# A change to a kernel

A Trainium2 kernel in Tile. Each change is traced through the code before it is run; then its result is given, and at the end why.

## The inputs

From the reference program:

~~~python
kernel_name = 'mk_adaln_ffn_d1_seqx_r2_fff9f0'
~~~

The reference program's inputs, by name, type and shape:

~~~text
x: float32 [4, 1024, 512]
cond_256: float32 [4, 128]
L0_cond_q_right: float32 [4, 128]
L0_cond_spectral_gate: float32 [1, 1, 1, 128]
L0_ffn_gate_w: float32 [8, 512]
L0_ffn_fc1_w: float32 [8, 2048, 512]
L0_ffn_fc1_b: float32 [8, 1, 2048]
L0_ffn_fc2_w: float32 [8, 2048, 512]
L0_ffn_fc2_b: float32 [8, 1, 512]
~~~

## The kernel

This version passes the check below. Parts that the changes do not touch are left out, as marked.

~~~python
from contextlib import ExitStack
import concourse.bass as bass
import concourse.tile as tile
from concourse import mybir
from concourse.ap import dram_disjoint_views
from concourse.masks import make_identity, make_upper_triangular
from concourse._compat import with_exitstack
F32 = mybir.dt.float32
BF16 = mybir.dt.bfloat16
F16 = mybir.dt.float16
I32 = mybir.dt.int32
AF = mybir.ActivationFunctionType
ALU = mybir.AluOpType
AX = mybir.AxisListType
PSUM = bass.MemoryType.PSUM
P = 128
D = 512
NJ = 4
E = 8
K = 2
H = 2048
N = 4096
NT = N // P
CAP = K * (N // E)
NS = E * CAP // P
HALF = 512
PER = HALF // P
NG = 4
HG = H // NG
HB = HG // 2
NHC = H // P
DB = D // 2
EPS = 1e-8
CW = 32
QT = P // CW
SIGN_L = ((1, -1, -1, -1), (1, 1, -1, 1), (1, 1, 1, -1), (1, -1, 1, 1))
SIGN_R = ((1, 1, 1, 1), (-1, 1, -1, 1), (-1, 1, 1, -1), (-1, -1, 1, 1))
@with_exitstack
def kernel_body(
    ctx: ExitStack,
    tc: tile.TileContext,
    x: bass.AP,
# ... lines 43 to 50 left out
):
    nc = tc.nc
    V = nc.vector
    const = ctx.enter_context(tc.tile_pool(name="const", bufs=1))
    wpool = ctx.enter_context(tc.tile_pool(name="wpool", bufs=2))
    wsum = ctx.enter_context(tc.tile_pool(name="wsum", bufs=1))
    dram = ctx.enter_context(tc.tile_pool(name="dram", bufs=1, space=bass.MemoryType.DRAM))
    choice = dram.tile([N, 4], F32, name="choice")
    q_sb = const.tile([P, 33 + NJ * E], F32, name="q_sb")
    gw_sb = q_sb[:, 33:].rearrange("p (i e) -> p i e", e=E)
    b1_sb = const.tile([P, E, NHC], F32, name="b1_sb")
    nc.sync.dma_start(q_sb, small)
    nc.scalar.dma_start(b1_sb, b1)
    ident = const.tile([P, P], F32, name="ident")
    picked = const.tile([P, NT, 4], F32, name="picked")
    M = const.tile([P, NJ, NJ], F32, name="M")
    slot_tok = const.tile([P, NS], I32, name="slot_tok")
    slot_add = const.tile([P, NS], I32, name="slot_add")
    slot_cho = const.tile([P, NS], I32, name="slot_cho")
    def load_w1(k):
        e, g = divmod(k, NG)
        w = wpool.tile([P, 2, 2, 2, HB], F32, tag="w1", name=f"w1_{k}")
        nc.sync.dma_start(w, w1[e, g])
        return w
    def load_w2(k):
        e, g = divmod(k, NG)
        w = wpool.tile([P, 2, 2, D], F32, tag="w2", name=f"w2_{k}")
        nc.sync.dma_start(
            w, w2[e, g * HG : (g + 1) * HG, :].rearrange("(a c p) d -> p a c d", p=P, c=2)
        )
        return w
    def sums(pool, tag, k, shape, b11, b12, b21, b22, minus=False):
        t = [pool.tile(shape, F32, tag=f"{tag}{i}", name=f"{tag}{i}_{k}") for i in range(4)]
        G = nc.gpsimd
        steps = [
            lambda: G.tensor_tensor(t[0], b12, b11, ALU.subtract),
            lambda: G.tensor_tensor(t[1], b22, t[0], ALU.subtract),
            lambda: G.tensor_tensor(t[2], *((b12, b22) if minus else (b22, b12)), ALU.subtract),
            lambda: G.tensor_tensor(t[3], b21, t[1], ALU.subtract),
        ]
        return [b11, b21, b22, t[3], t[0], t[1], t[2]], steps
    def left1(k, w):
        s = [wsum.tile([P, 2, HB], F32, tag=f"s{i}", name=f"s{i}_{k}") for i in range(4)]
        G = nc.gpsimd
        steps = [
            lambda: G.tensor_tensor(s[0], w[:, 1, 0], w[:, 1, 1], ALU.add),
            lambda: G.tensor_tensor(s[1], s[0], w[:, 0, 0], ALU.subtract),
            lambda: G.tensor_tensor(s[2], w[:, 0, 0], w[:, 1, 0], ALU.subtract),
            lambda: G.tensor_tensor(s[3], w[:, 0, 1], s[1], ALU.subtract),
        ]
        return [w[:, 0, 0], w[:, 0, 1], s[3], w[:, 1, 1], s[0], s[1], s[2]], steps
    HS = HALF // 2
    def left_sub(k, n, block):
        G = nc.gpsimd
        t = wsum.tile([P, 4, P], F32, tag=f"sub{n}", name=f"sub{n}_{k}")
        def b(m, c):
            return block[:, c, m * P : (m + 1) * P]
        steps = [
            lambda: G.tensor_tensor(t[:, 0], b(1, 0), b(1, 1), ALU.add),
            lambda: G.tensor_tensor(t[:, 1], t[:, 0], b(0, 0), ALU.subtract),
            lambda: G.tensor_tensor(t[:, 2], b(0, 0), b(1, 0), ALU.subtract),
            lambda: G.tensor_tensor(t[:, 3], b(0, 1), t[:, 1], ALU.subtract),
        ]
        return [b(0, 0), b(0, 1), t[:, 3], b(1, 1), t[:, 0], t[:, 1], t[:, 2]], steps
    def right_sub(pool, e, n, block):
        t = pool.tile([P, 4, HS], F32, tag=f"xsub{n}", name=f"xsub{n}_{e}")
        def b(c, h):
            return block[:, c, h * HS : (h + 1) * HS]
        steps = [
            lambda: V.tensor_tensor(t[:, 0], b(0, 1), b(0, 0), ALU.subtract),
            lambda: V.tensor_tensor(t[:, 1], b(1, 1), t[:, 0], ALU.subtract),
            lambda: V.tensor_tensor(t[:, 2], b(1, 1), b(0, 1), ALU.subtract),
            lambda: V.tensor_tensor(t[:, 3], b(1, 0), t[:, 1], ALU.subtract),
        ]
        return [b(0, 0), b(1, 0), b(1, 1), t[:, 3], t[:, 0], t[:, 1], t[:, 2]], steps
    def right2(k, w):
        return sums(
            wsum,
            "t",
            k,
            [P, 2, DB],
            w[:, 0, :, :DB],
            w[:, 0, :, DB:],
            w[:, 1, :, :DB],
            w[:, 1, :, DB:],
            minus=True,
        )
    KE = K * E
    TG = 16
    GROUPS = NT // TG
    TC = 8
    BIG = 1.5 * 2.0**23
    PT = CAP // P
    WIDE = 40.0
    with ExitStack() as rctx:
        rctx.enter_context(tc.manual_schedule())
        rp = rctx.enter_context(tc.tile_pool(name="rp", bufs=1))
        xp = rctx.enter_context(tc.tile_pool(name="xp", bufs=GROUPS * NJ))
        gp = rctx.enter_context(tc.tile_pool(name="gp", bufs=2))
        oh = rctx.enter_context(tc.tile_pool(name="oh", bufs=2))
        rps = rctx.enter_context(tc.tile_pool(name="rps", bufs=2, space=PSUM))
        tps = rctx.enter_context(tc.tile_pool(name="tps", bufs=1, space=PSUM))
        def bank(pool, tag, n=""):
            return pool.tile([P, 512], F32, tag=tag, name=f"{tag}{n}")
        xb = {}
        for g in range(GROUPS):
            for j in range(NJ):
                xb[g, j] = xp.tile([P, QT, TG * CW], F32, tag="xb", name=f"xb{g}_{j}")
                nc.sync.dma_start(xb[g, j], xt[g, j])
        w1_next, w2_next = load_w1(0), load_w2(0)
        sign = rp.tile([P, 2, NJ, NJ], F32, name="sign")
# ... lines 162 to 167 left out
        eps = rp.tile([P, 1], F32, name="eps")
        V.memset(eps, EPS)
        PK = 2
        Gw = rp.tile([P, PK, NJ, CW], F32, name="Gw")
        V.memset(Gw, 0.0)
        make_identity(nc, ident)
        upper = rp.tile([P, P], BF16, name="upper")
        make_upper_triangular(nc, upper, 1.0, diag=False)
        ones = rp.tile([P, P], BF16, name="ones")
        nc.gpsimd.memset(ones, 1.0)
        def iota(shape, pattern, base, mult, name):
            i = rp.tile(shape, I32, name=name + "_i")
            nc.gpsimd.iota(i, pattern=pattern, base=base, channel_multiplier=mult)
            return i
        MID = N // 2
        TILES = [P, E, PT]
# ... lines 184 to 195 left out
        SUM = 4
        PAD = TG - SUM
        cnt = [
            [rp.tile([P, PAD + TG + 1, KE], BF16, name=f"cnt{g}_{i}") for i in range(3)]
# ... lines 200 to 205 left out
        ss = rp.tile([P, 2], F32, name="ss")
        sq = rp.tile([P, 2, NJ], F32, name="sq")
        for s in range(2):
            nc.scalar.activation(sq[:, s], q4[:, s, 0, :], AF.Square, accum_out=ss[:, s : s + 1])
        rt = rp.tile([P, 2], F32, name="rt")
        nc.scalar.activation(rt, ss, AF.Sqrt, bias=eps)
        LR = rp.tile([P, 2, NJ, NJ], F32, name="LR")
        V.tensor_tensor(LR, q4, sign, ALU.mult)
        CUBE = [P, NJ, NJ, NJ]
        prod = rp.tile(CUBE, F32, name="prod")
# ... lines 216 to 222 left out
        GC = [P, NJ, E, NJ]
        gprod = rp.tile(GC, F32, name="gprod")
# ... lines 225 to 230 left out
        G = rp.tile([P, NJ, E], F32, name="G")
        V.tensor_reduce(G, gprod, AX.X, ALU.add)
        rr = rp.tile([P, 2], F32, name="rr")
        V.reciprocal(rr, rt)
        rt2 = rp.tile([P, 2], F32, name="rt2")
# ... lines 236 to 238 left out
        norm = rp.tile([P, 1], F32, name="norm")
# ... lines 240 to 243 left out
        rev = rp.tile([P, E], F32, name="rev")
        V.tensor_copy(rev, rev_i)
        mid = (P - 1) / 2
        lane = rp.tile([P, P, TC, K], F16, name="lane")
        tile_no = rp.tile([P, E, PT, TC, K], F16, name="tile_no")
        for k in range(K):
            lane_f = rp.tile([P, P], F32, name=f"lane_f{k}")
# ... lines 251 to 258 left out
            tile_f = rp.tile(TILES, F32, name=f"tile_f{k}")
# ... lines 260 to 266 left out
        tok_f = rp.tile([P, NT], F32, name="tok_f")
        V.tensor_copy(tok_f, tok_i)
        tok_no = rp.tile([P, NT, K], F16, name="tok_no")
        V.tensor_copy(tok_no, tok_f.unsqueeze(2).to_broadcast([P, NT, K]))
        place = rp.tile([P, PT], F32, name="place")
# ... lines 272 to 275 left out
        second = rp.tile([P, NT], F32, name="second")
        rank_first = rp.tile([P, NT, K], F32, name="rank_first")
        tok_ps = bank(tps, "tok_ps")[:, : K * NS].rearrange("p (k s) -> p k s", k=K)
        BK = TG // PK
# ... lines 280 to 293 left out
        def turned(g):
            t = gp.tile([P, BK, CW], F32, tag="lt", name=f"lts{g}")
            V.transpose(t.rearrange("p t w -> p (t w)"), lt_ps[g])
            lg[g] = t[:, :, : PK * E].rearrange("p b (s e) -> p s b e", s=PK)
        def choose(g):
            ts = slice(g * TG, (g + 1) * TG)
            mask = cnt[g][0][:, PAD : PAD + TG].rearrange("p t (k e) -> p t k e", k=K)
            def over_e(a):
                return a.unsqueeze(2).to_broadcast(T8)
            mx = gp.tile([P, TG], F32, tag="mx", name=f"mx{g}")
            V.tensor_reduce(mx.rearrange("p (s b) -> p s b", s=PK), lg[g], AX.X, ALU.max)
            d = gp.tile(T8, F32, tag="d", name=f"d{g}")
# ... lines 306 to 313 left out
            ex = gp.tile(T8, F32, tag="ex", name=f"ex{g}")
            nc.scalar.activation(ex, d, AF.Exp)
            q = gp.tile(T8, F32, tag="q", name=f"q{g}")
            V.scalar_tensor_tensor(q, d, 0.0, revb, ALU.is_equal, ALU.mult)
            for k in range(K):
# ... lines 319 to 321 left out
                if k == 0:
                    V.scalar_tensor_tensor(ex, mask[:, :, 0, :], -2.0, ex, ALU.mult, ALU.add)
                    V.tensor_reduce(second[:, ts], ex, AX.X, ALU.max)
                    q = gp.tile(T8, F32, tag="q", name=f"q1{g}")
# ... lines 326 to 352 left out
        def places(g):
            each = [P, TG, K]
            r = gp.tile([P, TG, KE], F32, tag="r", name=f"r{g}")
# ... lines 356 to 358 left out
            loc = gp.tile(each, F32, tag="loc", name=f"loc{g}")
            V.tensor_reduce(loc, r.rearrange("p t (k e) -> p t k e", k=K), AX.X, ALU.add)
            h = gp.tile(each, F32, tag="h", name=f"h{g}")
            V.tensor_scalar(h, loc, 1.0 / P, BIG, ALU.mult, ALU.add)
            V.tensor_scalar(h, h, BIG, None, ALU.subtract)
            lo = gp.tile(each, F16, tag="lo", name=f"lo{g}")
            hi = gp.tile(each, F16, tag="hi", name=f"hi{g}")
# ... lines 366 to 370 left out
        A, W = {}, {}
        def one_hots(g, c, hi, lo, parts=1, by_tile=True):
# ... lines 373 to 377 left out
            B = oh.tile(of_tile, F16, tag="B", name=f"B{g}_{c}")
            W[g, c] = oh.tile(of_tile, F16, tag="W", name=f"W{g}_{c}")
            A[g, c] = oh.tile([P, P, TC * K], F16, tag="A", name=f"A{g}_{c}")
            V.tensor_tensor(B, tile_no, hi.unsqueeze(1).to_broadcast(of_tile), ALU.is_equal)
            if by_tile:
                for t in range(TC):
# ... lines 384 to 387 left out
                    )
            else:
                V.tensor_tensor(W[g, c], B, tok.unsqueeze(1).to_broadcast(of_tile), ALU.mult)
            n = TC * K // parts
            for i in range(parts):
                part = slice(i * n, (i + 1) * n)
                V.tensor_tensor(
                    A[g, c][:, :, part],
                    lane[:, :, part],
                    lo[:, part].unsqueeze(1).to_broadcast([P, P, n]),
                    ALU.is_equal,
                )
        def tokens(g, c):
            for t in range(TC):
                for k in range(K):
                    nc.tensor.matmul(
                        tok_ps[:, k, :],
                        lhsT=A[g, c][:, :, t * K + k],
                        rhs=W[g, c][:, :, t * K + k],
                        start=g == 0 and c == 0 and t == 0 and k == 0,
                        stop=g == GROUPS - 1 and c == TG // TC - 1 and t == TC - 1,
                        skip_group_check=True,
                    )
        last = GROUPS - 1
# ... lines 412 to 426 left out
        total = rp.tile([P, KE], F32, name="total")
# ... lines 428 to 431 left out
        SE = [P, E, PT]
        placed = place.unsqueeze(1).to_broadcast(SE)
        left = [rp.tile(SE, F32, name=f"left{k}") for k in range(K)]
        has = rp.tile([P, K, E, PT], F32, name="has")
        any_ = rp.tile(SE, F32, name="any")
        has0 = has[:, 0]
        def of_e(k):
            return total[:, k * E : (k + 1) * E].unsqueeze(2).to_broadcast(SE)
        Q = nc.gpsimd
        Q.tensor_tensor(left[0], of_e(0), placed, ALU.subtract)
        Q.tensor_scalar(has0, left[0], 0.5, None, ALU.is_ge)
        Q.tensor_scalar(has[:, 1], has0, -1.0, 1.0, ALU.mult, ALU.add)
        Q.tensor_tensor(left[1], of_e(1), placed, ALU.add)
        Q.tensor_scalar(left[1], left[1], CAP - 0.5, None, ALU.is_ge)
        Q.tensor_tensor(any_, has0, left[1], ALU.add)
        Q.tensor_scalar(any_, any_, 0.5, -float(N), ALU.is_ge, ALU.mult)
        at = places(last)
        one_hots(last, 0, *at, parts=2)
        tokens(last, 0)
        one_hots(last, 1, *at, parts=2, by_tile=False)
        tokens(last, 1)
        any_ = any_.rearrange("p e s -> p (e s)")
        tok = rp.tile([P, K, NS], F32, name="tok")
        V.tensor_tensor(tok, tok_ps, has.rearrange("p k e s -> p k (e s)"), ALU.mult)
        tokf = rp.tile([P, NS], F32, name="tokf")
# ... lines 457 to 459 left out
        den = rp.tile([P, NT], F32, name="den")
        V.tensor_scalar(den, second, 1.0, None, ALU.add)
        V.reciprocal(picked[:, :, 0], den)
        V.tensor_tensor(picked[:, :, 1], second, picked[:, :, 0], ALU.mult)
        V.tensor_copy(picked[:, :, 2:], rank_first)
        t = rp.tile([P, NS], F32, name="t")
        V.tensor_scalar(t, tokf, -(P - 1) / 2, 1.0 / P, ALU.add, ALU.mult)
        V.tensor_scalar(t, t, BIG, None, ALU.add)
        V.tensor_scalar(t, t, BIG, None, ALU.subtract)
        u = rp.tile([P, NS], F32, name="u")
        V.scalar_tensor_tensor(u, t, -float(P), tokf, ALU.mult, ALU.add)
        V.scalar_tensor_tensor(u, u, float(NT), t, ALU.mult, ALU.add)
        V.tensor_copy(slot_cho, u)
    hp = ctx.enter_context(tc.tile_pool(name="hp", bufs=1))
    vp = ctx.enter_context(tc.tile_pool(name="vp", bufs=1))
    xdp = ctx.enter_context(tc.tile_pool(name="xdp", bufs=2))
    xtp = ctx.enter_context(tc.tile_pool(name="xtp", bufs=1))
    xgp = ctx.enter_context(tc.tile_pool(name="xgp", bufs=1))
    op = ctx.enter_context(tc.tile_pool(name="op", bufs=1))
    ap = ctx.enter_context(tc.tile_pool(name="ap", bufs=1))
    sp = ctx.enter_context(tc.tile_pool(name="sp", bufs=2))
    ps_x = ctx.enter_context(tc.tile_pool(name="ps_x", bufs=1, space=PSUM))
    ps_1 = ctx.enter_context(tc.tile_pool(name="ps_1", bufs=4, space=PSUM))
    ps_2 = ctx.enter_context(tc.tile_pool(name="ps_2", bufs=3, space=PSUM))
    SLOTS = CAP // P
    LEFT, RIGHT = slice(0, DB), slice(DB, D)
    STORED = (0, 1, 4, 5, 2, 3, 6, 7)
    NK = E * NG
    LAG = 2
    slots_of = [xgp.tile([P, PER, D], F32, name=f"rows{half}") for half in range(2)]
    def gather(e, st, src, at):
        t = slots_of[at // PER][:, at % PER]
        s = e * SLOTS + st
        nc.gpsimd.indirect_dma_start(
            out=t,
            out_offset=None,
            in_=src,
            in_offset=bass.IndirectOffsetOnAxis(ap=slot_tok[:, s : s + 1], axis=0),
        )
        return t
    def bank1(name):
        return ps_1.tile([P, HALF], F32, tag="p1", name=name)
    beside = [hp.tile([P, 4, 2, HALF], F32, name=f"beside{i}") for i in range(2)]
    unused = [hp.tile([P, 2, HALF], F32, name=f"hidden{i}") for i in range(3)]
    stored, turned_of = {}, {}
    out_of = dram_disjoint_views(out, SLOTS)
    class Rows:
        def __init__(self, e):
            self.e = e
            self.c = sp.tile([P, SLOTS, 4], F32, tag="c", name=f"c_{e}")
            self.w = sp.tile([P, SLOTS], F32, tag="w", name=f"w_{e}")
            self.rows = [None] * SLOTS
        def gather_choice(self, st):
            s = self.e * SLOTS + st
            nc.gpsimd.indirect_dma_start(
                out=self.c[:, st, :],
                out_offset=None,
                in_=choice,
                in_offset=bass.IndirectOffsetOnAxis(ap=slot_cho[:, s : s + 1], axis=0),
            )
        def gather_rows(self, st):
            assert self.e == E - 1 or STORED.index(st) in turned_of[self.e + 1]
            self.rows[st] = gather(self.e, st, out, STORED.index(st))
        def weights(self):
            mine = sp.tile([P, SLOTS, K], F32, tag="mine", name=f"mine_{self.e}")
            V.tensor_scalar(mine, self.c[:, :, K:], float(E - self.e), None, ALU.is_equal)
            V.tensor_tensor(mine, mine, self.c[:, :, :K], ALU.mult)
            V.tensor_reduce(self.w, mine, AX.X, ALU.add)
        def weigh(self, st, acc, columns=slice(0, D)):
            r = self.rows[st][:, columns]
            V.scalar_tensor_tensor(r, acc, self.w[:, st : st + 1], r, ALU.mult, ALU.add)
        def scatter(self, st):
            s = self.e * SLOTS + st
            stored.setdefault(self.e, set()).add(st)
            nc.gpsimd.indirect_dma_start(
                out=out_of[st],
                out_offset=bass.IndirectOffsetOnAxis(ap=slot_add[:, s : s + 1], axis=0),
                in_=self.rows[st],
                in_offset=None,
                bounds_check=N - 1,
                oob_is_err=False,
            )
        def store(self, st, acc):
            if self.e == E - 1:
                self.weigh(st, acc)
                self.scatter(st)
                return
            nc.scalar.activation(acc, acc, AF.Copy, scale=self.w[:, st : st + 1])
            r = self.rows[st]
            nc.gpsimd.tensor_tensor(r, acc, r, ALU.add)
            self.scatter(st)
    class Slots:
        def __init__(self, e):
            self.e = e
            self.a = xdp.tile([P, NJ, HALF], F32, tag="xa", name=f"xa_{e}")
            self.c = xtp.tile([P, 2, HALF], F32, tag="xc", name=f"xc_{e}")
            self.b = xdp.tile([P, 2, HALF], F32, tag="xb", name=f"xb_{e}")
            self.rotated = 0
        def gather(self, half):
            for st in range(half * PER, (half + 1) * PER):
                gather(self.e, st, x, st)
        def gather_ahead(self, t, half, st):
            s = self.e * SLOTS + half * PER + st
            nc.gpsimd.indirect_dma_start(
                out=t,
                out_offset=None,
                in_=xq,
                in_offset=bass.IndirectOffsetOnAxis(ap=slot_tok[:, s : s + 1], axis=0),
            )
        def exchange(self, t, half, at, b):
            assert self.e == 1 or all(
                STORED[half * PER + st] in stored[self.e - 2] for st in range(at, at + t.shape[1])
            )
            for q in range(QT):
                nc.sync.dma_start(
                    slots_of[half][
                        q * CW : (q + 1) * CW, at : at + t.shape[1], b * P : (b + 1) * P
                    ],
                    t[b * CW : (b + 1) * CW, :, q * P : (q + 1) * P],
                )
        def arrive(self, half, part):
            n = PER if half == 0 else 2
            t = self.a if half == 0 else self.b
            at = part // 2 * n
            if part % 2 == 0:
                return [
                    lambda st=st: self.gather_ahead(t[:, st], half, at + st) for st in range(n)
                ]
            return [lambda b=b: self.exchange(t, half, at, b) for b in range(QT)]
        def turn_squares(self, half, j, t):
            V.transpose(
                t.rearrange("p (a w) -> p a w", w=CW),
                slots_of[half].rearrange("p s (q j w) -> p j (s q) w", q=QT, j=NJ)[:, j],
            )
            if j == NJ - 1:
                for st in range(PER):
                    turned_of.setdefault(self.e, set()).add(half * PER + st)
        def steps(self, half):
            bank = {}
            def squares(j):
                bank[j] = self.bank(half, j, ps_x, "xps")
                self.turn_squares(half, j, bank[j])
# ... lines 602 to 609 left out
        def of(self, half, i):
            return self.a[:, i] if half == 0 else (self.c[:, i] if i < 2 else self.b[:, i - 2])
        def bank(self, half, j, pool, tag):
            return pool.tile([P, HALF], F32, tag=tag, name=f"xps_{self.e}_{half}_{j}")
        def transpose(self, half, j, st, t):
            nc.tensor.transpose(
                t[:, st * P : (st + 1) * P], slots_of[half][:, st, j * P : (j + 1) * P], ident
            )
        def add(self, half, i, j, t):
            self.rotated += i == NJ - 1
            self.weighted(self.of(half, i), i, j, t)
        def weighted(self, to, i, j, t):
            if j == 0:
                nc.scalar.activation(to, t, AF.Copy, scale=M[:, i, 0:1])
            else:
                V.scalar_tensor_tensor(to, t, M[:, i, j : j + 1], to, ALU.mult, ALU.add)
        def factors(self):
            return sums(
                xtp,
                "x",
                self.e,
                [P, 2, HALF],
                self.a[:, :2],
                self.c,
                self.a[:, 2:],
                self.b,
            )
# ... lines 637 to 639 left out
    def turn(n=1):
        for _ in range(n):
            if background:
                background.pop(0)()
        if fetches:
            fetches.pop(0)()
    def product2(out, st0, factors, n, first, tiles=range(2)):
        for m in tiles:
            for c in range(2):
                nc.tensor.matmul(
                    out[m] if isinstance(out, list) else out[:, m],
                    lhsT=factors[0][n][:, c, (st0 + m) * P : (st0 + m + 1) * P],
                    rhs=factors[1][n][:, c, :],
                    start=first and c == 0 and (m == 0 or isinstance(out, list)),
                    stop=c == 1,
                    skip_group_check=True,
                )
        if st0 + 2 == PER and 1 in tiles and n in (2, 4, 5):
            unused.append(factors[0][n])
            if n == 2 and waiting:
                background.insert(0, waiting.pop())
    waiting = []
    def chain(k):
        h11, h22, h21, r12 = (beside[k % 2][:, i] for i in range(4))
        s1, s2 = unused.pop(0), unused.pop(0)
        hidden[k] = [h11, h21, None, h22, s1, s2, r12]
        def last():
            hidden[k][2] = s4 = unused.pop(0)
            V.tensor_tensor(s4, h21, s2, ALU.subtract)
        background[:0] = [
            lambda: V.scalar_tensor_tensor(s1, r12, 0.0, h22, ALU.max, ALU.add),
            lambda: V.tensor_tensor(s2, s1, h11, ALU.subtract),
            lambda: V.scalar_tensor_tensor(r12, r12, 0.0, h11, ALU.max, ALU.subtract),
        ]
        (waiting if k else background).append(last)
    hidden = {}
    def relu(h):
        nc.scalar.activation(h, h, AF.Relu)
    def within(out, subs, n, i, first=False):
        nc.tensor.matmul(
            out,
            lhsT=subs[0][n][i],
            rhs=subs[1][n][i],
            start=first,
            stop=True,
            skip_group_check=True,
        )
    def layer1(k, factors, subs):
        e, g = divmod(k, NG)
        lo, hi = (b1_sb[:, e, g * 4 + 2 * a : g * 4 + 2 * a + 2] for a in range(2))
        h = beside[k % 2]
        h11, h22, h21, r12 = (h[:, i] for i in range(4))
        A, B = slice(0, HS), slice(HS, HALF)
        a = [bank1(f"a{m}_{k}") for m in range(2)]
        def half(out, m, n, first):
            for c in range(2):
                nc.tensor.matmul(
                    out,
                    lhsT=factors[0][n][:, c, m * P : (m + 1) * P],
                    rhs=factors[1][n][:, c, :],
                    start=first and c == 0,
                    stop=c == 1,
                    skip_group_check=True,
                )
        for m in range(2):
            half(a[m], m, 0, True)
            nc.scalar.activation(h11[:, m], a[m], AF.Identity, bias=lo[:, m : m + 1])
            yield
        for m in range(2):
            half(a[m], m, 5, False)
            nc.scalar.activation(r12[:, m], a[m], AF.Identity, bias=lo[:, m : m + 1])
            if m == 1:
                nc.scalar.activation(h21[:, m], a[m], AF.Identity, bias=hi[:, m : m + 1])
            yield
        def singles(bank, n, first=False):
            within(bank[:, A], subs, n, 1, first)
            within(bank[:, B], subs, n, 2)
        def both(bank, n, o, i, first=False):
            within(bank[:, A], subs, n, i, first)
            within(bank[:, B], subs, o, i)
        def add(two, m, half, bank):
            to = two[:, :, m, half]
            V.tensor_tensor(to, bank.rearrange("p (n s) -> p n s", n=2), to, ALU.add)
        def add_twice(two, bank):
            to = two[:, :, :, B]
            term = bank.rearrange("p (n s) -> p n s", n=2).unsqueeze(2).to_broadcast([P, 2, 2, HS])
            V.tensor_tensor(to, term, to, ALU.add)
        def add_to_both(two, m, half, term):
            to = two[:, :, m, half]
            V.tensor_tensor(to, term.unsqueeze(1).to_broadcast([P, 2, HS]), to, ALU.add)
        def add_pair(one, bank):
            V.tensor_tensor(one[:, 0], bank, one[:, 0], ALU.add)
        two = h[:, 0:3:2]
        t, u = bank1(f"t1_{k}"), bank1(f"u1_{k}")
        singles(a[0], 6)
        nc.scalar.activation(h21[:, 0], a[0], AF.Identity, bias=hi[:, 0:1])
        both(t, 1, 6, 0, True)
        add(two, 0, A, t)
        yield
        both(t, 1, 6, 5)
        add(two, 0, B, t)
        both(u, 1, 6, 4, True)
        add_twice(two, u)
        yield
        both(t, 1, 6, 6)
        add(two, 1, B, t)
        singles(u, 1, True)
        add_pair(h11, u)
        yield
        both(t, 1, 6, 3)
        add(two, 1, A, t)
        relu(h11)
        yield
        nc.scalar.activation(h22[:, 1], h21[:, 1], AF.Copy)
        two = h[:, 1:4:2]
        b, t4 = bank1(f"b_{k}"), bank1(f"t4_{k}")
        singles(b, 4, True)
        V.tensor_tensor(h22[:, 0], b, h21[:, 0], ALU.add)
        within(t4[:, A], subs, 4, 0, True)
        add_to_both(two, 0, A, t4[:, A])
        yield
        within(t4[:, A], subs, 4, 5)
        within(t4[:, B], subs, 4, 4)
        add_to_both(two, 0, B, t4[:, A])
        to = two[:, :, :, B]
        term = t4[:, B].unsqueeze(1).unsqueeze(1).to_broadcast([P, 2, 2, HS])
        V.tensor_tensor(to, term, to, ALU.add)
        yield
        three = h[:, 2:4]
        t, u = bank1(f"t3_{k}"), bank1(f"u3_{k}")
        singles(b, 2)
        within(t4[:, A], subs, 4, 6)
        add_to_both(two, 1, B, t4[:, A])
        both(t, 3, 2, 0, True)
        add_pair(r12, b)
        add(three, 0, A, t)
        yield
        within(t4[:, A], subs, 4, 3)
        add_to_both(two, 1, A, t4[:, A])
        relu(h22)
        both(t, 3, 2, 5)
        add(three, 0, B, t)
        both(u, 3, 2, 4, True)
        add_twice(three, u)
        yield
        both(t, 3, 2, 6)
        add(three, 1, B, t)
        singles(u, 3, True)
        add_pair(h21, u)
        yield
        both(t, 3, 2, 3)
        add(three, 1, A, t)
        relu(h21)
        chain(k)
        yield
    PAIRS = (slice(0, 2 * P), slice(2 * P, 4 * P))
    def layer1_plain(k, w, x):
        e, g = divmod(k, NG)
        lo, hi = (b1_sb[:, e, g * 4 + 2 * a : g * 4 + 2 * a + 2] for a in range(2))
        h11, h22, h21, r12 = (beside[k % 2][:, i] for i in range(4))
        for half in range(2):
            to = ((h11, lo, AF.Relu), (h21, hi, AF.Relu)) if half == 0 else (
                (h22, hi, AF.Relu), (r12, lo, AF.Identity))
            blocks = (0, 1) if half == 0 else (1, 0)
            ps = [[bank1(f"p{half}{n}{m}_{k}") for m in range(2)] for n in range(2)]
            read = None
            parts = PAIRS if half == 0 else (slice(0, HALF),)
            for at, i in ((at, i) for at in parts for i in range(NJ)):
                done = i == NJ - 1 and at.stop == HALF
                for n, block in enumerate(blocks):
                    for m in range(2):
                        nc.tensor.matmul(
                            ps[n][m][:, at],
                            lhsT=w[:, block, i // 2, i % 2, m * P : (m + 1) * P],
                            rhs=x.of(half, i)[:, at],
                            start=i == 0 and at.start == 0,
                            stop=i == NJ - 1,
                            skip_group_check=True,
                        )
                        if read:
                            read()
                            read = None
                        if done:
                            h, bias, func = to[n]
                            read = lambda h=h[:, m], ps=ps[n][m], func=func, b=bias[:, m : m + 1]: (
                                nc.scalar.activation(h, ps, func, bias=b)
                            )
                if done:
                    read()
                if half == 1 and done:
                    chain(k)
                if len(parts) == 1 or i % 2:
                    yield
    def first_layers():
        xs = Slots(0)
# ... lines 835 to 837 left out
        def banks(half):
            return [xs.bank(half, j, *((ps_x, "xps") if j == 3 else (ps_2, "p2"))) for j in range(NJ)]
        def rotated(half):
            t = banks(half)
            for st in range(PER):
                for j in range(NJ):
                    xs.transpose(half, j, st, t[j])
            for i in range(NJ):
                for j in range(NJ):
                    xs.add(half, i, j, t[j])
# ... lines 848 to 864 left out
        rotated_by_pairs()
        xf, fill = xs.factors()
        left_f, w1_t = None, None
        w1_of = {}
        lefts, right_subs = {}, {}
        TURN_OF_SUM = {8: 2, 11: 0, 12: 1, 13: 3}
        nxt = None
        ARRIVE = (
            {
# ... lines 874 to 889 left out
        for k in range(NK):
            e, g = divmod(k, NG)
            if k + 1 < NK:
                w1_t = load_w1(k + 1)
                if k == 0:
                    loaded[1] = load_w2(1)
                w1_of[k + 1] = w1_t
                left_n, steps = left1(k + 1, w1_t)
            else:
                left_n, steps = None, []
            if g == 0 and e + 1 < E:
                nxt = Slots(e + 1)
# ... lines 902 to 904 left out
            if k == 0:
                rights[0], more = right2(0, w2_next)
                lefts[1], first_sub = left_sub(1, 1, w1_t[:, 0, 1])
                lefts[6], second_sub = left_sub(1, 6, left_n[6])
                for f in [*more, *steps, *first_sub, *second_sub]:
                    f()
            ahead = {i: [] for i in range(14)}
            def later(steps, turns):
                for f, i in zip(steps, turns):
                    ahead[i].append(f)
            if k:
                for n, block, turns in (
                    (4, left_f[4], (2, 2, 3, 3)),
                    (2, left_f[2], (4, 4, 5, 5)),
                    (3, w1_of[k][:, 1, 1], (6, 6, 7, 7)),
                ):
                    lefts[n], more = left_sub(k, n, block)
                    later(more, turns)
                if k == 1 or g == 0:
                    for n, turns in (
                        (6, (2, 2, 3, 3)),
                        (4, (3, 4, 4, 5)),
                        (2, (2, 4, 7, 10)),
                        (3, (3, 5, 8, 10)),
                    ):
                        right_subs[n], more = right_sub(xtp, e, n, xf[n])
                        later(more, turns)
                if k == 1:
                    right_subs[1], more = right_sub(xtp, e, 1, xf[1])
                    later(more, (0, 0, 1, 1))
                units = layer1(k, (left_f, xf), (dict(lefts), right_subs))
            else:
                units = layer1_plain(k, w1_next, xs)
            for i, _ in enumerate(units):
                now[:] = k, i
                if k > 1 and i == 3:
                    loaded[k] = load_w2(k)
                if k:
                    if i == 8 and k + 1 < NK:
                        for n, block, turns in (
                            (1, w1_of[k + 1][:, 0, 1], (8, 8, 9, 9)),
                            (6, left_n[6], (9, 10, 10, 11)),
                        ):
                            lefts[n], more = left_sub(k + 1, n, block)
                            later(more, turns)
                        if g == NG - 1:
                            right_subs[1], more = right_sub(xtp, e + 1, 1, xf_n[1])
                            later(more, (10, 12, 12, 13))
                    for f in ahead[i]:
                        f()
                if k == 0 and i == 2:
                    rotated(1)
                    for f in fill:
                        f()
                if k == 0 and i == 1:
                    nc.scalar.dma_start(choice.rearrange("(p t) c -> p t c", p=P), picked)
                    nc.scalar.dma_start(*(a.rearrange("(b r) d -> r b d", r=PT) for a in (out, x)))
                if e + 1 < E:
                    for part in ARRIVE[e > 0].get((g, i), ()):
                        fetches.extend(nxt.arrive(*part))
                    if (g, i) in (((1, 7), (2, 6)) if e else ((1, 11), (2, 6))):
                        background.extend(nxt.steps(g - 1))
                if k and left_n and i in TURN_OF_SUM:
                    steps[TURN_OF_SUM[i]]()
                if k and fill_n and i >= 10:
                    assert nxt.rotated == 2 * NJ
                    fill_n.pop(0)()
                yield
            left_f = left_n
            if g == NG - 1 and e + 1 < E:
                xf = xf_n
    loaded = {}
    rights = {}
    biases = {}
    def load_b2(e):
        b2_sb = op.tile([P, D], F32, tag="b2", name=f"b2_{e}")
        nc.gpsimd.dma_start(b2_sb, b2[e : e + 1, :].to_broadcast([P, D]))
        biases[e] = b2_sb.unsqueeze(1).to_broadcast([P, 4, D])
    def second_layers():
        accs, rows = {}, {}
        def banks(name, separate):
            if separate:
                return [bank1(f"{name}_{m}")[:, :DB] for m in range(2)]
            return ps_2.tile([P, 2, DB], F32, tag="p2", name=name)
        def add(to, a, b):
            if isinstance(a, list):
                for m in range(2):
                    V.tensor_tensor(to[:, m], a[m], b[:, m], ALU.add)
            else:
                V.tensor_tensor(to, a, b, ALU.add)
        def start(k, st0):
            e, g = divmod(k, NG)
            before = biases[e] if g == 0 else accs[st0]
            a = banks(f"a2_{k}_{st0}", (k, st0) == units[-1])
            v1 = vp.tile([P, 2, DB], F32, tag="v", name=f"v1_{k}_{st0}")
            product2(a, st0, (hidden[k], rights[k]), 0, True)
            add(v1, a, before[:, :2, :DB])
            return a, v1
        units = [(k, st0) for k in range(NK) for st0 in range(0, PER, 2)]
        a, v1 = start(0, 0)
        yield
        for n, (k, st0) in enumerate(units):
            e, g = divmod(k, NG)
            if g == 0:
                before = biases[e]
                acc = accs[st0] = ap.tile([P, 4, D], F32, tag=f"acc{st0}", name=f"acc{st0}_{e}")
            else:
                before = acc = accs[st0]
            factors = (hidden[k], rights[k])
            if g == 2 and st0 == 0:
                r = rows[e] = Rows(e)
                fetches.extend(lambda st=st, r=r: r.gather_choice(st) for st in range(SLOTS))
            if g == (NG - 1 if e + 1 < E else 2) and st0 == 0:
                fetches.extend(lambda st=st, r=rows[e]: r.gather_rows(st) for st in STORED)
            if g == NG - 1 and st0 == 0:
                background.append(rows[e].weights)
                if e + 1 < E:
                    fetches.append(lambda e=e: load_b2(e + 1))
            top, low = slice(0, 2), slice(2, 4)
            o11, o12 = acc[:, top, :DB], acc[:, top, DB:]
            o21, o22 = acc[:, low, :DB], acc[:, low, DB:]
            i12, i21, i22 = before[:, top, DB:], before[:, low, :DB], before[:, low, DB:]
            b = ps_2.tile([P, 2, DB], F32, tag="p2", name=f"b2_{k}_{st0}")
            product2(b, st0, factors, 1, True)
            V.tensor_tensor(o11, b, v1, ALU.add)
            yield
            product2(a, st0, factors, 5, False)
            add(o12, a, i12)
            yield
            tiles = STORED[2 * st0 : 2 * st0 + 4]
            last = n + 1 == len(units)
            if last:
                while background or fetches:
                    turn()
                r = rows[e]
                for m in range(2):
                    r.weigh(tiles[m], o11[:, m], LEFT)
                    r.weigh(tiles[m], o12[:, m], RIGHT)
                    r.weigh(tiles[2 + m], i21[:, m], LEFT)
                b = banks("b_last", True)
                product2(b, st0, factors, 4, True)
                add(o22, b, i22)
                product2(a, st0, factors, 6, False)
                add(o22, a, o22)
                for m in range(2):
                    product2(b, st0, factors, 2, False, (m,))
                    r.weigh(tiles[m], b[m], RIGHT)
                    r.scatter(tiles[m])
                for m in range(2):
                    r.weigh(tiles[2 + m], o22[:, m], RIGHT)
                for m in range(2):
                    product2(a, st0, factors, 3, False, (m,))
                    r.weigh(tiles[2 + m], a[m], LEFT)
                    r.scatter(tiles[2 + m])
                return
            product2(b, st0, factors, 4, True)
            yield
            product2(a, st0, factors, 6, False)
            V.tensor_tensor(o22, a, i22, ALU.add)
            V.tensor_tensor(o22, b, o22, ALU.add)
            yield
            last_of_group = st0 + 2 == PER
            if last_of_group and k + 1 < NK:
                rights[k + 1], more = right2(k + 1, loaded[k + 1])
            ahead = start(*units[n + 1])
            yield
            product2(a, st0, factors, 3, False)
            V.tensor_tensor(o21, a, i21, ALU.add)
            if last_of_group and k + 1 < NK:
                for f in more[:3]:
                    f()
            yield
            product2(b, st0, factors, 2, False)
            V.tensor_tensor(o12, b, o12, ALU.add)
            if last_of_group and k + 1 < NK:
                more[3]()
            if g == NG - 1:
                for i, st in enumerate(tiles):
                    background.append(
                        lambda st=st, r=rows[e], a=acc[:, i, :]: r.store(st, a)
                    )
            yield
            a, v1 = ahead
    PACE = (
        [(1, 1)] * 2 + [(1, 1)] * 4 + [(0, 0)] + [(0, 1)] * 5 + [(1, 1), (0, 0)],
# ... lines 1090 to 1093 left out
    with tc.manual_schedule():
        first, second = first_layers(), second_layers()
        for _ in range(2 * NJ + LAG):
            next(first)
            turn()
        going = True
        while going:
            going = False
            for n, gen in enumerate((first, second)):
                if next(gen, "end") != "end":
                    going = True
                k, i = now
                turn(1 if k in (0, NK - 1) else PACE[3 if k == 1 else min(k % NG, 2)][i][n])
        while background:
            turn()
def kernel(**inputs):
# ... lines 1110 to 1136 left out
    for name, v in laid.items():
        v = np.ascontiguousarray(v)
        arrays[f"in_{name}_dram"] = v
        args.append(
            nc.dram_tensor(
# ... lines 1142 to 1144 left out
    args.append(nc.dram_tensor("out_0_dram", (N, D), F32, kind="ExternalOutput").ap())
# ... lines 1146 to 1150 left out
~~~

## The check

Each version is built for the chip and then run in the instruction-level simulator with its race detector on. The run must end, and the outputs must be finite and agree with the reference within bounds. A version can fail by a data race, a semaphore race, a deadlock, NaN or inf, wrong values, a read of memory that it has not written, or a refusal by the build. The simulator fills memory that was never written with NaN and refuses most reads of bytes that still belong to an earlier tile. Tile gives a tile its slot at its first write; tiles of one tag take their slots in the order in which the code first writes them, while other ready work may be reordered; a deadlock over slots is found when the kernel is built.

## Change 1, to the kernel above

~~~diff
--- before.py
+++ after.py
@@ -100,9 +100,9 @@
         ]
         return [w[:, 0, 0], w[:, 0, 1], s[3], w[:, 1, 1], s[0], s[1], s[2]], steps
     HS = HALF // 2
-    def left_sub(k, n, block):
+    def left_sub(k, n, block, tag=None):
         G = nc.gpsimd
-        t = wsum.tile([P, 4, P], F32, tag=f"sub{n}", name=f"sub{n}_{k}")
+        t = wsum.tile([P, 4, P], F32, tag=f"sub{tag or n}", name=f"sub{n}_{k}")
         def b(m, c):
             return block[:, c, m * P : (m + 1) * P]
         steps = [
@@ -471,7 +471,6 @@
         V.scalar_tensor_tensor(u, u, float(NT), t, ALU.mult, ALU.add)
         V.tensor_copy(slot_cho, u)
     hp = ctx.enter_context(tc.tile_pool(name="hp", bufs=1))
-    vp = ctx.enter_context(tc.tile_pool(name="vp", bufs=1))
     xdp = ctx.enter_context(tc.tile_pool(name="xdp", bufs=2))
     xtp = ctx.enter_context(tc.tile_pool(name="xtp", bufs=1))
     xgp = ctx.enter_context(tc.tile_pool(name="xgp", bufs=1))
@@ -704,11 +703,8 @@
         for m in range(2):
             half(a[m], m, 0, True)
             nc.scalar.activation(h11[:, m], a[m], AF.Identity, bias=lo[:, m : m + 1])
-            yield
-        for m in range(2):
-            half(a[m], m, 5, False)
-            nc.scalar.activation(r12[:, m], a[m], AF.Identity, bias=lo[:, m : m + 1])
             if m == 1:
+                nc.scalar.activation(r12[:, m], a[m], AF.Identity, bias=lo[:, m : m + 1])
                 nc.scalar.activation(h21[:, m], a[m], AF.Identity, bias=hi[:, m : m + 1])
             yield
         def singles(bank, n, first=False):
@@ -727,20 +723,39 @@
         def add_to_both(two, m, half, term):
             to = two[:, :, m, half]
             V.tensor_tensor(to, term.unsqueeze(1).to_broadcast([P, 2, HS]), to, ALU.add)
+        def add_twice_to_both(two, term):
+            to = two[:, :, :, B]
+            term = term.unsqueeze(1).unsqueeze(1).to_broadcast([P, 2, 2, HS])
+            V.tensor_tensor(to, term, to, ALU.add)
         def add_pair(one, bank):
             V.tensor_tensor(one[:, 0], bank, one[:, 0], ALU.add)
-        two = h[:, 0:3:2]
-        t, u = bank1(f"t1_{k}"), bank1(f"u1_{k}")
+        two, three = h[:, 0:3:2], h[:, 2:4]
+        t5 = bank1(f"t5_{k}")
+        singles(a[0], 5)
+        nc.scalar.activation(r12[:, 0], a[0], AF.Identity, bias=lo[:, 0:1])
+        within(t5[:, A], subs, 5, 0, True)
+        yield
         singles(a[0], 6)
         nc.scalar.activation(h21[:, 0], a[0], AF.Identity, bias=hi[:, 0:1])
+        within(t5[:, B], subs, 5, 4)
+        add_to_both(three, 0, A, t5[:, A])
+        yield
+        t, u = bank1(f"t1_{k}"), bank1(f"u1_{k}")
+        within(t5[:, A], subs, 5, 5)
+        add_to_both(three, 0, B, t5[:, A])
+        add_twice_to_both(three, t5[:, B])
         both(t, 1, 6, 0, True)
         add(two, 0, A, t)
         yield
+        within(t5[:, A], subs, 5, 6)
+        add_to_both(three, 1, B, t5[:, A])
         both(t, 1, 6, 5)
         add(two, 0, B, t)
         both(u, 1, 6, 4, True)
         add_twice(two, u)
         yield
+        within(t5[:, A], subs, 5, 3)
+        add_to_both(three, 1, A, t5[:, A])
         both(t, 1, 6, 6)
         add(two, 1, B, t)
         singles(u, 1, True)
@@ -761,11 +776,8 @@
         within(t4[:, A], subs, 4, 5)
         within(t4[:, B], subs, 4, 4)
         add_to_both(two, 0, B, t4[:, A])
-        to = two[:, :, :, B]
-        term = t4[:, B].unsqueeze(1).unsqueeze(1).to_broadcast([P, 2, 2, HS])
-        V.tensor_tensor(to, term, to, ALU.add)
-        yield
-        three = h[:, 2:4]
+        add_twice_to_both(two, t4[:, B])
+        yield
         t, u = bank1(f"t3_{k}"), bank1(f"u3_{k}")
         singles(b, 2)
         within(t4[:, A], subs, 4, 6)
@@ -913,8 +925,9 @@
                 for f, i in zip(steps, turns):
                     ahead[i].append(f)
             if k:
+                lefts[5], more = left_sub(k, 5, left_f[5], 4)
+                later(more, (0, 1, 2, 3))
                 for n, block, turns in (
-                    (4, left_f[4], (2, 2, 3, 3)),
                     (2, left_f[2], (4, 4, 5, 5)),
                     (3, w1_of[k][:, 1, 1], (6, 6, 7, 7)),
                 ):
@@ -922,17 +935,19 @@
                     later(more, turns)
                 if k == 1 or g == 0:
                     for n, turns in (
-                        (6, (2, 2, 3, 3)),
-                        (4, (3, 4, 4, 5)),
-                        (2, (2, 4, 7, 10)),
-                        (3, (3, 5, 8, 10)),
+                        (5, (1, 2, 3, 4)),
+                        (6, (2, 3, 4, 5)),
+                        (4, (5, 6, 7, 9)),
+                        (2, (6, 7, 10, 11)),
+                        (3, (7, 10, 11, 12)),
                     ):
                         right_subs[n], more = right_sub(xtp, e, n, xf[n])
                         later(more, turns)
                 if k == 1:
                     right_subs[1], more = right_sub(xtp, e, 1, xf[1])
                     later(more, (0, 0, 1, 1))
-                units = layer1(k, (left_f, xf), (dict(lefts), right_subs))
+                its = dict(lefts)
+                units = layer1(k, (left_f, xf), (its, right_subs))
             else:
                 units = layer1_plain(k, w1_next, xs)
             for i, _ in enumerate(units):
@@ -950,6 +965,9 @@
                         if g == NG - 1:
                             right_subs[1], more = right_sub(xtp, e + 1, 1, xf_n[1])
                             later(more, (10, 12, 12, 13))
+                    if i == 6:
+                        its[4], more = left_sub(k, 4, left_f[4])
+                        later(more, (7, 7, 8, 9))
                     for f in ahead[i]:
                         f()
                 if k == 0 and i == 2:
@@ -994,9 +1012,13 @@
                 V.tensor_tensor(to, a, b, ALU.add)
         def start(k, st0):
             e, g = divmod(k, NG)
-            before = biases[e] if g == 0 else accs[st0]
+            if g == 0:
+                before = biases[e]
+                accs[st0] = ap.tile([P, 4, D], F32, tag=f"acc{st0}", name=f"acc{st0}_{e}")
+            else:
+                before = accs[st0]
             a = banks(f"a2_{k}_{st0}", (k, st0) == units[-1])
-            v1 = vp.tile([P, 2, DB], F32, tag="v", name=f"v1_{k}_{st0}")
+            v1 = accs[st0][:, :2, :DB]
             product2(a, st0, (hidden[k], rights[k]), 0, True)
             add(v1, a, before[:, :2, :DB])
             return a, v1
@@ -1005,11 +1027,8 @@
         yield
         for n, (k, st0) in enumerate(units):
             e, g = divmod(k, NG)
-            if g == 0:
-                before = biases[e]
-                acc = accs[st0] = ap.tile([P, 4, D], F32, tag=f"acc{st0}", name=f"acc{st0}_{e}")
-            else:
-                before = acc = accs[st0]
+            acc = accs[st0]
+            before = biases[e] if g == 0 else acc
             factors = (hidden[k], rights[k])
             if g == 2 and st0 == 0:
                 r = rows[e] = Rows(e)
~~~

### Trace

1. The hunks in order.
 - `left_sub` gains `tag`, so a tile can use tag `sub4` under another name.
 - Pool `vp` goes.
 - In `layer1`, `half(a[m], m, 5, False)` goes. `r12[:, 1]` and `h21[:, 1]` are written from product 0 alone.
 - New helper `add_twice_to_both`; new PSUM tile `t5` of tag `p1`. Product 5 is split into seven small products, spread over the pieces between yields.
 - The `t4` double add becomes a call, and `three` is defined earlier.
 - In `first_layers`, `lefts[5]` is made on tag `sub4` with turns (0, 1, 2, 3). `right_subs[5]` is new, with other right turns moved.
 - `its = dict(lefts)`, and `its[4]` is made at i == 6 with turns (7, 7, 8, 9).
 - In `start`, `acc` is allocated there and `v1` becomes `accs[st0][:, :2, :DB]`.

2. Algebra of product 5. Product 5 belongs in h21, h22 and r12.
 - `three = h[:, 2:4]` is h21 and r12. h22 is copied or summed from h21 in piece 8, after the last product 5 add.
 - The small products give (0,A)=0+1, (0,B)=0+5+4+2, (1,B)=0+5+6+4, (1,A)=0+5+6+3.
 - The new lines give 1 and 2 through `singles(a[0], 5)`, 0 into (0,A), 0+5 into (0,B), 4 into both B halves, then 6 and 3. That agrees, provided the operands hold their values.

3. PSUM bits. `within(t5[:, A], subs, 5, 0, True)` clears the bits of the whole bank in the written quadrants, by the Trainium skill's PSUM page. The later `within(t5[:, B], subs, 5, 4)` without start therefore overwrites. Further A products add where the bit is set. `singles(a[0], 5)` adds to columns that product 0 set. Nothing is wrong here.

4. Slots of tag `p1`, four buffers. The sequence is a0, a1, t5, t1, u1, b, t4, t3, u3.
 - u1 needs a1, last read by the h21[:, 1] activation in piece 1; u1 is first written in piece 5.
 - b needs a0, last read by the h21[:, 0] activation in piece 3.
 - t4 needs t5, last read in piece 6; t4 starts in piece 8.
 - t3 needs u1 and u3 needs t1, both read by piece 7.
 - The next a0 needs b, read in piece 10. No cycle arises.

5. Yields. Old `layer1`: 14 pieces. New: two for product 0, one for singles 5, one for singles 6, then 4, 5, 6, 7, 8, 9, 10, 11, 12, 13. Still 14, so `ahead` of size 14 and the pace indices still match.

6. When does `ahead[i]` run? `for i, _ in enumerate(units)` resumes the generator first, so piece i is emitted, and then `for f in ahead[i]: f()`. A value needed in piece j must be in a turn below j.

7. Right operands of 5, turns (1, 2, 3, 4). The list is [b00, b10, b11, t3, t0, t1, t2].
 - Index 4 is t0, turn 1, read in piece 3.
 - Index 5 is t1, turn 2, read in piece 4.
 - Index 6 is t2, turn 3, read in piece 5.
 - Index 3 is t3, turn 4, read in piece 6.
 - Indices 0, 1 and 2 are plain blocks. All are in time.

8. Other right operands. Product 6: turns 2, 3, 4, 5, against index 4 in piece 5, 5 in piece 5, 6 in piece 6 and 3 in piece 7. In time. Product 4: turns 5, 6, 7, 9 against pieces 9, 9, 10, 11. In time. Products 2 and 3: t0 by 7, t1 by 10 for piece 11, t2 by 11 for piece 12, t3 by 12 for piece 13. In time.

9. Left operands of 5, turns (0, 1, 2, 3). The left list differs: `[b(0, 0), b(0, 1), t[:, 3], b(1, 1), t[:, 0], t[:, 1], t[:, 2]]`. Index 2 is `t[:, 3]`, written by the fourth step, `G.tensor_tensor(t[:, 3], b(0, 1), t[:, 1], ALU.subtract)`, at turn 3. Who reads index 2? `singles(a[0], 5)` ends in `within(bank[:, B], subs, n, 2)`, in piece 2.
 At k = 1:
 - piece 0, then t0 is written
 - piece 1, then t1 is written
 - piece 2 reads `t[:, 3]`
 - t2 is written
 - piece 3, then t3 is written

 The read is emitted two positions before its writer, so no read-after-write edge can exist; the later write only waits for the read.

10. What bytes are there? Tag `sub4` has one slot in `wsum`, a pool open for the whole kernel. k = 0 makes only `sub1` and `sub6`, so at k = 1 the slot has just been taken by t0's write and its last quarter was never written. At k = 2 that quarter still holds what tile `sub4_1` left. Either way the stationary operand is not this tile's data.

11. `its[4]`, created at i == 6, turns (7, 7, 8, 9). Piece 8 runs `singles(b, 4, True)`, which needs index 2, t3, at turn 9. The same fault appears again. Indices 4 and 5 (turn 7, piece 9) and 6 (turn 8, piece 10) are in time. `its` is the very dict handed to `layer1`, so the late entry is seen.

12. Reuse of slot `sub4`: `sub5_k` is last read at index 6 in piece 5, and `sub4_k` is first written at turn 7. `sub4_k` is last read in piece 10, and the next `sub5` starts at the next k. No cycle.

13. `v1` inside acc. For g > 0, `add(v1, a, before[:, :2, :DB])` is in place, and `o11 = b + v1` is in place with equal patterns. For g == 0 the new acc takes its slot in `start`, one piece group earlier than before, while the old `acc0` stores may still be in `background`. Whether four stores are drained in time depends on the PACE rows and `steps`, which are partly left out. That is open and cannot be used as a finding.

14. Space: minus 2 KiB for `v`, plus 4 KiB for `xsub5`; the total cannot be formed from the printed lines. New operands are SBUF matmul inputs and VectorE adds with one PSUM input, which are legal.

15. Weighing. The certain fault is the left operand `t[:, 3]` of product 5, read in piece 2 of k = 1 before anything writes it. It holds on every schedule. A slot cycle over `acc0` at build is possible but unproven. The forecast is that the run stops on a read of memory never written, with NaN spreading from it as the nearest other reading.

Verdict before the run: it reads memory that it has not written, or goes out of bounds (chance of passing: 4 in 100).

### Result

The version read memory that it had not written, or went out of bounds.

~~~text
RuntimeError: Attempt to read data for sbuf tensor sub5_1_801 (id: 143) accessed memory that's uninitialized
~~~

## Trying a fix

Step 9 already found it: `sub5_1` in the message is n = 5 and k = 1, read in piece 2 before turn 3 writes `t[:, 3]`; 801 and id 143 look like suffixes from the tools. Step 11 names the same slip for `its[4]`, so both turn lists are mended.

~~~diff
--- before.py
+++ after.py
@@ -927,5 +927,5 @@
             if k:
                 lefts[5], more = left_sub(k, 5, left_f[5], 4)
-                later(more, (0, 1, 2, 3))
+                later(more, (0, 0, 1, 1))
                 for n, block, turns in (
                     (2, left_f[2], (4, 4, 5, 5)),
@@ -968,5 +968,5 @@
                     if i == 6:
                         its[4], more = left_sub(k, 4, left_f[4])
-                        later(more, (7, 7, 8, 9))
+                        later(more, (7, 7, 8, 7))
                     for f in ahead[i]:
                         f()
~~~

`t[:, 3]` of `sub5` is now emitted at turn 1 for piece 2, and that of `sub4` at turn 7 for piece 8, each after its `t[:, 1]`. The slot of `sub4` is last read in pieces 10 and 5, so neither first write closes a cycle. No tile is added, and the earlier build got past space and slots. What remains is a fault that the stopped run hid, in values or in the early `acc` writes. Chance of passing: 87 in 100.

The patched version passed the check.

The pass confirms that both turn lists in this form end the bad read, and that values, slots and space hold here; the patched version was not run on a chip. It cures the fault: both late writers now precede their readers. Product 5's split stays whole. Given up is some spreading of the GpSimd steps: three steps of `sub4_k` now share turn 7 with the last two of `sub3_k`. No run tested the second hunk alone. The printed lines show no third list to mend.

## Why change 1 failed

The deciding rule comes from the code and from how Tile forms dependencies: a step in turn i precedes only the pieces after i, and a read takes its producer from accesses emitted before it. Before the change these lines were safe because product 5 read whole blocks of `left_f[5]`, and the left steps of product 4 had turns (2, 2, 3, 3), well before piece 8.

A chip would be harmed: the matmul would load weights never computed for this tile, giving wrong sums.

The trace in hindsight. Step 9 decided it, with the rule of step 6 and the unwritten quarter of step 10. Step 11's second fault is real by the code, though no run showed it alone; the patched version mends it too. Step 13 left the earlier `acc` slot open because of left-out PACE rows and `steps`, and step 14 left the space total open. The patched version keeps both, so this check settles them there. Step 10's case at k = 2 was not run unpatched.

To carry over. When a large product is split into small ones fed by steps queued between generator pieces, match each list index to the step that writes it, for left and right lists separately, and require its turn to be below the first piece that reads it.
